# A change to a kernel

A Trainium2 kernel in raw Bass. Each change is traced through the code before it is run; then its result is given, and at the end why.

## The inputs

From the reference program:

~~~python
kernel_name = 'mk_adj_resnorm_d2_adj_r2_0d8848'
_drawn_inputs = setup_inputs
def setup_inputs(seed: int=0):
    np.random.seed(seed)
    _w = jnp.asarray
    def _rec_inputs():
        import jax
        import jax.numpy as jnp
        _gk = jax.random.key(seed)
        x = -0.0005207 + 1.001 * jax.random.normal(jax.random.fold_in(_gk, 1), (4096, 128), jnp.float32)
        _a = jax.random.bernoulli(jax.random.fold_in(_gk, 2), 0.00195312, (4096, 4096))
        _a = jnp.logical_or(_a, jnp.swapaxes(_a, -1, -2))
        _a = jnp.logical_or(_a, jnp.eye(4096, dtype=bool))
        _af = _a.astype(jnp.float32)
        _af = _af * jax.random.uniform(jax.random.fold_in(_gk, 3), (4096, 4096), jnp.float32, 0.05, 5.41998)
        adj = _af
        return (x, adj)
    x, adj = _rec_inputs()
    def _L0_gnn_setup():
        import jax, jax.numpy as jnp
        import numpy as np
        N = 4096
        C = 128
        key = jax.random.key(seed)
        k1, k2, k3 = jax.random.split(key, 3)
        x = jax.random.normal(k1, (N, C), dtype=jnp.float32)
        evals = jax.random.uniform(k2, (N,), dtype=jnp.float32)
        evecs = jax.random.normal(k3, (N, N), dtype=jnp.float32)
        t = jnp.ones((1,), dtype=jnp.float32)
        return {'x': x, 'evals': evals, 'evecs': evecs, 't': t}
    _L0_gnn_all = _L0_gnn_setup()
    _L0_gnn_in = {k: v for k, v in _L0_gnn_all.items() if k in ('evals', 't')}
    del _L0_gnn_all
    def _L1_gnn_setup():
        import jax, jax.numpy as jnp
        import numpy as np
        N = 4096
        F_IN = 128
        F_OUT = 128
        key = jax.random.key(seed)
        k1, k2, k3, k4 = jax.random.split(key, 4)
        x = jax.random.normal(k1, (N, F_IN), dtype=jnp.float32)
        adj = jax.random.uniform(k2, (N, N), dtype=jnp.float32)
        bound = 1.0 / np.sqrt(F_IN)
        W = jax.random.uniform(k3, (F_OUT, F_IN), minval=-bound, maxval=bound, dtype=jnp.float32)
        b = jax.random.uniform(k4, (F_OUT,), minval=-bound, maxval=bound, dtype=jnp.float32)
        return {'x': x, 'adj': adj, 'W': W, 'b': b}
    _L1_gnn_all = _L1_gnn_setup()
    _L1_gnn_in = {k: v for k, v in _L1_gnn_all.items() if k in ('W', 'b')}
    del _L1_gnn_all
    return {'x': x, 'adj': adj, 'L0_gnn_evals': _L0_gnn_in['evals'], 'L0_gnn_t': _L0_gnn_in['t'], 'L1_gnn_W': _L1_gnn_in['W'], 'L1_gnn_b': _L1_gnn_in['b']}
def setup_inputs(seed=0):
    import zlib
    import numpy as np
    out = dict(_drawn_inputs(seed))
    spreads = {}
    factors = {}
    for name, (base, spread) in spreads.items():
        noise = np.random.default_rng([zlib.crc32(name.encode()), seed]).standard_normal(out[name].shape)
        drawn = base * np.exp(spread * noise) if base else spread * noise
        out[name] = jnp.asarray(drawn.astype(out[name].dtype))
    for name, factor in factors.items():
        out[name] = (out[name] * factor).astype(out[name].dtype)
    return out
~~~

## The kernel

This version passes the check below. Lines that stand in the diff are not repeated here, as marked.

~~~python
import concourse.bass as bass
from concourse import mybir
from contextlib import ExitStack
def spectral_gcn_kernel(
    nc: bass.Bass,
    x: bass.AP,
    adj: bass.AP,
    adj_t: bass.AP,
    evals: bass.AP,
    t: bass.AP,
    w_t: bass.AP,
    b: bass.AP,
    out: bass.AP,
):
    fp32 = mybir.dt.float32
    fp32r = mybir.dt.float32r
    ALU = mybir.AluOpType
    ACT = mybir.ActivationFunctionType
    P = nc.NUM_PARTITIONS
    N, C = x.shape
    TILES = N // P
    BANKS = 8
# ... lines 23 to 39 stand in the diff
    with ctx:
        def sb(name, shape, dt=fp32):
            return ctx.enter_context(nc.sbuf_tensor(name, shape, dt))
# ... lines 43 to 56 stand in the diff
        evals_sb = sb("evals_sb", [P, TILES])
        t_sb = sb("t_sb", [P, 1])
        t_eff = sb("t_eff", [P, 1])
        decay = sb("decay", [P, TILES])
        coefs = sb("coefs", [P, TILES])
        row_parts = sb("row_parts", [P, TILES, HALVES])
        row_sum = sb("row_sum", [P, TILES])
        row_zero = sb("row_zero", [P, TILES])
        row_safe = sb("row_safe", [P, TILES])
        row_keep = sb("row_keep", [P, TILES])
        row_pow = sb("row_pow", [P, TILES])
        d_inv = sb("d_inv", [P, TILES])
        minus_half = sb("minus_half", [P, TILES])
        stats = sb("stats", [P, 2, GROUP, 6])
        moments = sb("moments", [P, 2, GROUP, 2])
        var_eps = sb("var_eps", [P, 2, GROUP])
        rstd = sb("rstd", [P, 2, GROUP])
# ... lines 74 to 82 stand in the diff
        stat_ready = sem("stat_ready")
        products_done = sem("products_done")
        constants_ready = sem("constants_ready")
        decay_step = sem("decay_step")
        coefs_ready = sem("coefs_ready")
        bank_done = sem("bank_done")
# ... lines 89 to 95 stand in the diff
        norm_step = sem("norm_step")
        var_ready = sem("var_ready")
        rstd_ready = sem("rstd_ready")
# ... lines 99 to 147 stand in the diff
            act.dma_start(t_sb[:, :], t.partition_broadcast(P)).then_inc(small_loaded, 16)
            act.dma_start(w_t_sb[:, :], w_t).then_inc(weights_loaded, 16)
# ... lines 150 to 171 stand in the diff
                for n, k in enumerate(turn_order(pas)):
# ... lines 173 to 215 stand in the diff
                pe.wait_ge(evacuated, c + 1)
                for m in range(GROUP):
                    cols = slice(m * P, (m + 1) * P)
                    if pas < 2:
                        mm = pe.transpose(psum[k][:, cols], evac[c % EVAC][:, cols], identity[:, :])
                    else:
                        mm = pe.matmul(psum[k][:, cols], evac[c % EVAC][:, cols], w_t_sb[:, :],
                                       start=True, stop=True)
                mm.then_inc(turned, 1)
            def last_products(pas):
                m = GROUP - 1
# ... lines 227 to 241 stand in the diff
                for n in range(BANKS - TURN_LAG, BANKS):
                    turn(pas, n)
            pe.wait_ge(constants_ready, 3)
# ... lines 245 to 255 stand in the diff
            pool.memset(minus_half[:, :], -0.5).then_inc(constants_ready, 1)
            pool.memset(identity[:, :], 0.0).then_inc(constants_ready, 1)
            pool.wait_ge(constants_ready, 2)
# ... lines 259 to 321 stand in the diff
        def _(dve):
            dve.wait_ge(small_loaded, 32)
# ... lines 324 to 338 stand in the diff
                steps[0] += 1
                dve.wait_ge(norm_step, steps[0])
            def row_stats(c, rows):
                s = c % 2
                for m in range(GROUP):
                    last = dve.bn_stats(stats[:, s, m, :], rows[:, m, :])
# ... lines 345 to 427 stand in the diff
    from concourse import mybir as _mybir
    from concourse.bass_utils import run_bass_kernel_spmd as _run
    x, adj = _np.asarray(inputs["x"]), _np.asarray(inputs["adj"])
    n, c = x.shape
    partitions = 128
    laid_out = {
        "x": x,
        "adj": adj,
        "adj_t": adj.T,
        "evals": _np.asarray(inputs["L0_gnn_evals"]).reshape(n // partitions, partitions).T,
        "t": _np.asarray(inputs["L0_gnn_t"]),
        "w_t": _np.asarray(inputs["L1_gnn_W"]).T,
        "b": _np.asarray(inputs["L1_gnn_b"]),
    }
    nc = _bacc.Bacc("TRN2", target_bir_lowering=False, num_devices=1)
    arrays, args = {}, []
    for name, a in laid_out.items():
        a = _np.ascontiguousarray(a)
        arrays[f"in_{name}_dram"] = a
        args.append(nc.dram_tensor(f"in_{name}_dram", a.shape, _mybir.dt.from_np(a.dtype), kind="ExternalInput").ap())
    args.append(nc.dram_tensor("out_0_dram", (n, c), _mybir.dt.float32, kind="ExternalOutput").ap())
    spectral_gcn_kernel(nc, *args)
    r = _run(nc, [arrays], core_ids=[0])
    return r.results[0]["out_0_dram"]
~~~

## The check

Each version is built for the chip and then run in the instruction-level simulator with its race detector on. The run must end, and the outputs must be finite and agree with the reference within bounds. A version can fail by a data race, a semaphore race, a deadlock, NaN or inf, wrong values, a read of memory that it has not written, or a refusal by the build. The simulator fills memory that was never written with NaN and refuses most reads of bytes that still belong to an earlier tile.

## Change 1, to the kernel above

~~~diff
--- before.py
+++ after.py
@@ -23,17 +23,19 @@
     BANK = N // BANKS
     GROUP = BANK // P
     GROUPS = TILES // GROUP
-    RAW = GROUP
+    RAW = 8
+    ROUNDS = TILES // RAW
     HALVES = 2
     HALF = N // HALVES
     HALF_BANKS = BANKS // HALVES
-    SPLIT = 4
+    UNITS = TILES * HALVES
+    HIGHS = 4
+    LOWS = 2
     STAT = GROUP
-    EVAC = 3
+    EVAC = 2
     TURN_LAG = 2
-    PEELED = BANKS // GROUP + 1
+    SPLITS_AT = (3, 7)
     EPS = 1e-5
-    LAST = TILES * HALVES
     x_v = x.rearrange("(t p) c -> p t c", p=P)
     out_v = out.rearrange("(t p) c -> p t c", p=P)
     ctx = ExitStack()
@@ -43,14 +45,13 @@
         def sem(name):
             return ctx.enter_context(nc.semaphore(name))
         raw = [sb(f"raw{s}", [P, N]) for s in range(RAW)]
-        high = [sb(f"high{s}", [P, HALF], fp32r) for s in range(SPLIT)]
-        low = [sb(f"low{s}", [P, HALF], fp32r) for s in range(SPLIT)]
+        high = [sb(f"high{s}", [P, HALF], fp32r) for s in range(HIGHS)]
+        low = [sb(f"low{s}", [P, HALF], fp32r) for s in range(LOWS)]
+        stat_row = sb("stat_row", [P, C])
         stat_high = [sb(f"stat_high{s}", [P, C], fp32r) for s in range(STAT)]
         stat_low = [sb(f"stat_low{s}", [P, C], fp32r) for s in range(STAT)]
         nodes = sb("nodes", [P, TILES, C])
-        scaled = sb("scaled", [P, TILES, C])
         evac = [sb(f"evac{s}", [P, BANK]) for s in range(EVAC)]
-        result = [sb(f"result{s}", [P, GROUP, C]) for s in range(2)]
         identity = sb("identity", [P, P])
         w_t_sb = sb("w_t_sb", [C, C])
         bias_row = sb("bias_row", [P, C])
@@ -74,9 +75,10 @@
         psum = [ctx.enter_context(nc.psum_tensor(f"bank{k}", [P, BANK], fp32)) for k in range(BANKS)]
         x_loaded = sem("x_loaded")
         x_rest_loaded = sem("x_rest_loaded")
-        half_loaded = sem("half_loaded")
+        x_back = [sem(f"x_back{s}") for s in range(2)]
         small_loaded = sem("small_loaded")
         weights_loaded = sem("weights_loaded")
+        half_loaded = sem("half_loaded")
         raw_loaded = [sem(f"raw_loaded{s}") for s in range(RAW)]
         high_ready = sem("high_ready")
         low_ready = sem("low_ready")
@@ -89,7 +91,6 @@
         evacuated = sem("evacuated")
         turned = sem("turned")
         bank_read = sem("bank_read")
-        scaled_ready = sem("scaled_ready")
         row_step = sem("row_step")
         row_pow_ready = sem("row_pow_ready")
         d_inv_ready = sem("d_inv_ready")
@@ -99,49 +100,47 @@
         normed = sem("normed")
         bias_added = sem("bias_added")
         result_ready = sem("result_ready")
-        stored = [sem(f"stored{s}") for s in range(2)]
+        stored = sem("stored")
         block = ctx.enter_context(nc.Block())
         def first_tile(pas):
             return RAW if pas == 1 else 0
-        def raw_round(pas, g):
-            return (g + 1, g + 1 + GROUPS, g + 2 * GROUPS)[pas]
         def turn_order(pas):
             first = first_tile(pas + 1) // GROUP
             return [first] + [k for k in range(BANKS) if k != first]
-        def groups(engine, start, end, body):
-            with engine.Fori(start, end) as g:
-                for m in range(GROUP):
-                    body(g, m)
+        def tiles_of(k):
+            return slice(k * GROUP, (k + 1) * GROUP)
+        def loop(engine, start, end, tiles, body):
+            with engine.Fori(start, end) as i:
+                for m in range(tiles):
+                    body(i, m, i * tiles + m)
+        def peeled(start, end, tiles, body):
+            for j in range(start, end):
+                body(j // tiles, j % tiles, j)
         @block.sync
         def _(sp):
-            def load(source, pas, g, m, row):
-                if not (pas == 0 and isinstance(g, int) and g == 0):
-                    sp.wait_ge(low_ready, (g * GROUP + (pas * TILES + m - RAW + 1)) * HALVES)
+            def load(source, pas, m, j, row):
+                sp.wait_ge(low_ready, (j + (pas * TILES - RAW + 1)) * HALVES)
                 sp.dma_start(raw[m][:, :], source[bass.ds(row, P), :]).then_inc(raw_loaded[m], 16)
-            sp.dma_start(nodes[:, 0:GROUP, :], x_v[:, 0:GROUP, :]).then_inc(x_loaded, 16)
+            sp.dma_start(nodes[:, tiles_of(0), :], x_v[:, tiles_of(0), :]).then_inc(x_loaded, 16)
             sp.dma_start(raw[0][:, 0:HALF], adj[0:P, 0:HALF]).then_inc(half_loaded, 16)
             sp.dma_start(raw[0][:, HALF:N], adj[0:P, HALF:N]).then_inc(raw_loaded[0], 16)
-            load(adj, 0, 0, 1, P)
-            sp.dma_start(nodes[:, GROUP:TILES, :], x_v[:, GROUP:TILES, :]).then_inc(x_rest_loaded, 16)
-            for m in range(2, GROUP):
-                load(adj, 0, 0, m, m * P)
-            with sp.Fori(1, GROUPS) as g:
-                for m in range(GROUP):
-                    load(adj, 0, g, m, (g * GROUP + m) * P)
-            with sp.Fori(0, GROUPS - 1) as g:
-                for m in range(GROUP):
-                    load(adj_t, 1, g, m, (g * GROUP + m + RAW) * P)
-            for m in range(GROUP):
-                load(adj_t, 1, GROUPS - 1, m, m * P)
-            with sp.Fori(1, GROUPS) as g:
-                for m in range(GROUP):
-                    load(adj_t, 2, g, m, (g * GROUP + m) * P)
+            for m in range(1, RAW):
+                if m == 3:
+                    sp.dma_start(nodes[:, GROUP:TILES, :], x_v[:, GROUP:TILES, :]).then_inc(x_rest_loaded, 16)
+                sp.dma_start(raw[m][:, :], adj[m * P:(m + 1) * P, :]).then_inc(raw_loaded[m], 16)
+            loop(sp, 1, ROUNDS, RAW, lambda i, m, j: load(adj, 0, m, j, j * P))
+            loop(sp, 0, ROUNDS - 1, RAW, lambda i, m, j: load(adj_t, 1, m, j, (j + RAW) * P))
+            for m in range(RAW):
+                load(adj_t, 1, m, TILES - RAW + m, m * P)
+            sp.wait_ge(stat_ready, 2 * TILES)
+            retained = slice(0, RAW)
+            sp.dma_start(nodes[:, retained, :], x_v[:, retained, :]).then_inc(x_back[0], 16)
+            sp.dma_start(nodes[:, RAW:TILES, :], x_v[:, RAW:TILES, :]).then_inc(x_back[1], 16)
+            loop(sp, 1, ROUNDS, RAW, lambda i, m, j: load(adj_t, 2, m, j, j * P))
             for k in range(BANKS):
                 sp.wait_ge(result_ready, k + 1)
-                sp.dma_start(out_v[:, k * GROUP:(k + 1) * GROUP, :], result[k % 2][:, :, :])\
-                    .then_inc(stored[k % 2], 16)
-            for s in range(2):
-                sp.wait_ge(stored[s], 16 * BANKS // 2)
+                sp.dma_start(out_v[:, tiles_of(k), :], nodes[:, tiles_of(k), :]).then_inc(stored, 16)
+            sp.wait_ge(stored, 16 * BANKS)
         @block.scalar
         def _(act):
             act.dma_start(evals_sb[:, :], evals).then_inc(small_loaded, 16)
@@ -150,22 +149,22 @@
             act.dma_start(bias_row[:, :], b.partition_broadcast(P)).then_inc(weights_loaded, 16)
             act.wait_ge(decay_step, 2)
             act.activation(coefs[:, :], decay[:, :], ACT.Exp).then_inc(coefs_ready, 1)
-            def split_high(pas, g, m):
-                very_first = pas == 0 and isinstance(g, int) and g == 0
+            def split_high(pas, i, m, j):
+                very_first = pas == 0 and isinstance(j, int)
+                filled = (1, 1 + ROUNDS, 2 * ROUNDS)[pas] + i
                 for h in range(HALVES):
-                    if very_first and m == 0 and h == 0:
+                    if very_first and j == 0 and h == 0:
                         act.wait_ge(half_loaded, 16)
                     else:
-                        act.wait_ge(raw_loaded[m], 16 * raw_round(pas, g))
-                    u = (g * GROUP + (pas * TILES + m)) * HALVES + h
-                    slot = (m * HALVES + h) % SPLIT
-                    if not (very_first and m * HALVES + h < SPLIT):
-                        act.wait_ge(products_done, u - (SPLIT - 1))
+                        act.wait_ge(raw_loaded[m], 16 * filled)
+                    slot = (m * HALVES + h) % HIGHS
+                    u = (j + pas * TILES) * HALVES + h
+                    if not (very_first and u < HIGHS):
+                        act.wait_ge(products_done, u - (HIGHS - 1))
                     piece = raw[m][:, h * HALF:(h + 1) * HALF]
                     if pas == 0:
                         act.activation(high[slot][:, :], piece, ACT.Copy,
-                                       accum_out=row_parts[:, bass.ds(g * GROUP + m, 1), h])\
-                            .then_inc(high_ready, 1)
+                                       accum_out=row_parts[:, bass.ds(j, 1), h]).then_inc(high_ready, 1)
                     else:
                         act.activation(high[slot][:, :], piece, ACT.Copy).then_inc(high_ready, 1)
             def evacuate(pas):
@@ -173,43 +172,41 @@
                     c = pas * BANKS + n
                     h, behind = divmod(n, HALF_BANKS)
                     if behind == HALF_BANKS - 1:
-                        act.wait_ge(products_done, (pas + 1) * LAST - HALVES + h + 1)
+                        act.wait_ge(products_done, (pas + 1) * UNITS - HALVES + h + 1)
                     else:
                         act.wait_ge(bank_done, (pas * HALVES + h) * (HALF_BANKS - 1) + behind + 1)
                     if c >= EVAC:
                         act.wait_ge(turned, c - EVAC + 1)
                     act.activation(evac[c % EVAC][:, :], psum[k][:, :], ACT.Copy).then_inc(evacuated, 1)
-            for m in range(GROUP):
-                split_high(0, 0, m)
-            groups(act, 1, GROUPS, lambda g, m: split_high(0, g, m))
+            peeled(0, RAW, RAW, lambda i, m, j: split_high(0, i, m, j))
+            loop(act, 1, ROUNDS, RAW, lambda i, m, j: split_high(0, i, m, j))
             for pas in (1, 2):
-                split_high(pas, 0, 0)
+                split_high(pas, 0, 0, 0)
                 evacuate(pas - 1)
-                for m in range(1, GROUP):
-                    split_high(pas, 0, m)
-                groups(act, 1, GROUPS, lambda g, m: split_high(pas, g, m))
+                peeled(1, RAW, RAW, lambda i, m, j: split_high(pas, i, m, j))
+                loop(act, 1, ROUNDS, RAW, lambda i, m, j: split_high(pas, i, m, j))
             evacuate(2)
         @block.tensor
         def _(pe):
             def product(k, stationary, part, start=False, stop=False):
                 cols = slice((k % HALF_BANKS) * BANK, (k % HALF_BANKS + 1) * BANK)
                 return pe.matmul(psum[k][:, :], stationary[:, :], part[:, cols], start=start, stop=stop)
-            def products(pas, g, m, first=False):
-                pe.wait_ge(stat_ready, g * GROUP + (pas * TILES + m + 1))
+            def products(pas, m, j, first=False):
+                pe.wait_ge(stat_ready, j + (pas * TILES + 1))
                 for h in range(HALVES):
-                    u = (g * GROUP + (pas * TILES + m)) * HALVES + h
-                    slot = (m * HALVES + h) % SPLIT
+                    u = (j + pas * TILES) * HALVES + h
+                    high_slot, low_slot = (m * HALVES + h) % HIGHS, (m * HALVES + h) % LOWS
                     banks = range(h * HALF_BANKS, (h + 1) * HALF_BANKS)
                     if first and pas:
                         pe.wait_ge(bank_read, (pas - 1) * BANKS + (h + 1) * HALF_BANKS)
                     pe.wait_ge(high_ready, u + 1)
                     for k in banks:
-                        product(k, stat_low[m], high[slot], start=first)
+                        product(k, stat_low[m], high[high_slot], start=first)
                     for k in banks:
-                        product(k, stat_high[m], high[slot])
+                        product(k, stat_high[m], high[high_slot])
                     pe.wait_ge(low_ready, u + 1)
                     for k in banks:
-                        mm = product(k, stat_high[m], low[slot])
+                        mm = product(k, stat_high[m], low[low_slot])
                     mm.then_inc(products_done, 1)
             def turn(pas, n):
                 k, c = turn_order(pas)[n], pas * BANKS + n
@@ -227,15 +224,15 @@
                 pe.wait_ge(stat_ready, (pas + 1) * TILES)
                 for n, k in enumerate(turn_order(pas)):
                     h = n // HALF_BANKS
-                    slot = (m * HALVES + h) % SPLIT
-                    u = (pas + 1) * LAST - HALVES + h
+                    high_slot, low_slot = (m * HALVES + h) % HIGHS, (m * HALVES + h) % LOWS
+                    u = (pas + 1) * UNITS - HALVES + h
                     if n % HALF_BANKS == 0:
                         pe.wait_ge(high_ready, u + 1)
-                    product(k, stat_low[m], high[slot])
-                    product(k, stat_high[m], high[slot])
+                    product(k, stat_low[m], high[high_slot])
+                    product(k, stat_high[m], high[high_slot])
                     if n % HALF_BANKS == 0:
                         pe.wait_ge(low_ready, u + 1)
-                    mm = product(k, stat_high[m], low[slot], stop=True)
+                    mm = product(k, stat_high[m], low[low_slot], stop=True)
                     mm.then_inc(products_done if n % HALF_BANKS == HALF_BANKS - 1 else bank_done, 1)
                     if n >= TURN_LAG:
                         turn(pas, n - TURN_LAG)
@@ -245,11 +242,9 @@
             for pas in range(3):
                 if pas == 2:
                     pe.wait_ge(weights_loaded, 32)
-                for m in range(GROUP):
-                    products(pas, 0, m, first=(m == 0))
-                groups(pe, 1, GROUPS - 1, lambda g, m: products(pas, g, m))
-                for m in range(GROUP - 1):
-                    products(pas, GROUPS - 1, m)
+                peeled(0, GROUP, GROUP, lambda i, m, j: products(pas, m, j, first=(j == 0)))
+                loop(pe, 1, GROUPS - 1, GROUP, lambda i, m, j: products(pas, m, j))
+                peeled(TILES - GROUP, TILES - 1, GROUP, lambda i, m, j: products(pas, m, j))
                 last_products(pas)
         @block.gpsimd
         def _(pool):
@@ -259,63 +254,67 @@
             pool.affine_select(out=identity[:, :], in_=identity[:, :], compare_op=ALU.not_equal, fill=1.0,
                                base=0, pattern=[[-1, P]], channel_multiplier=1)\
                 .then_inc(constants_ready, 1)
-            def split_stationary(pas, g, m):
-                source = nodes if pas == 0 else scaled
-                tile = g * GROUP + (m + first_tile(pas))
-                q = g * GROUP + (pas * TILES + m)
+            def split_stationary(pas, m, j):
+                q = j + pas * TILES
+                tile = j + first_tile(pas)
                 if isinstance(tile, int):
                     tile %= TILES
-                rows = source[:, bass.ds(tile, 1), :].rearrange("p a c -> p (a c)")
+                rows = nodes[:, bass.ds(tile, 1), :]
+                flat = rows.rearrange("p a c -> p (a c)")
                 pool.wait_ge(x_loaded, 16)
-                if not (pas == 0 and isinstance(g, int) and g == 0):
+                if not (isinstance(j, int) and q < STAT):
                     pool.wait_ge(products_done, (q - (STAT - 1)) * HALVES)
-                pool.tensor_copy(stat_high[m][:, :], rows)
+                if pas == 2:
+                    pool.tensor_tensor(stat_row[:, :].unsqueeze(1), rows,
+                                       d_inv[:, bass.ds(tile, 1)].unsqueeze(2).broadcast_to([P, 1, C]), ALU.mult)
+                    pool.drain()
+                    flat = stat_row[:, :]
+                pool.tensor_copy(stat_high[m][:, :], flat)
                 pool.drain()
-                pool.tensor_tensor(stat_low[m][:, :], rows, stat_high[m][:, :].bitcast(fp32), ALU.subtract)\
+                pool.tensor_tensor(stat_low[m][:, :], flat, stat_high[m][:, :].bitcast(fp32), ALU.subtract)\
                     .then_inc(stat_ready, 1)
             def rstds(c):
                 pool.wait_ge(var_ready, c + 1)
+                pool.tensor_scalar(var_eps[:, c % 2, :], moments[:, c % 2, :, 1], EPS, None, ALU.add)
+                pool.drain()
                 pool.tensor_tensor(rstd[:, c % 2, :], var_eps[:, c % 2, :], minus_half[:, 0:GROUP], ALU.pow)\
                     .then_inc(rstd_ready, 1)
-            def scale_rows(k):
-                tiles = slice(k * GROUP, (k + 1) * GROUP)
-                pool.wait_ge(normed, k + 1)
-                pool.tensor_tensor(scaled[:, tiles, :], nodes[:, tiles, :],
-                                   d_inv[:, tiles].unsqueeze(2).broadcast_to([P, GROUP, C]), ALU.mult)\
-                    .then_inc(scaled_ready, 1)
-                pool.wait_ge(scaled_ready, k + 1)
+            def add_bias(group):
+                pool.drain()
+                rows = nodes[:, bass.ds(group * GROUP, GROUP), :]
+                pool.tensor_tensor(rows, rows, bias_row[:, :].unsqueeze(1).broadcast_to([P, GROUP, C]), ALU.add)\
+                    .then_inc(bias_added, 1)
             pool.wait_ge(x_loaded, 16)
-            for m in range(GROUP):
-                split_stationary(0, 0, m)
+            peeled(0, GROUP, GROUP, lambda i, m, j: split_stationary(0, m, j))
             pool.wait_ge(x_rest_loaded, 16)
-            groups(pool, 1, GROUPS, lambda g, m: split_stationary(0, g, m))
+            loop(pool, 1, GROUPS, GROUP, lambda i, m, j: split_stationary(0, m, j))
             pool.wait_ge(bank_read, 1)
-            for m in range(GROUP):
-                split_stationary(1, 0, m)
+            peeled(0, GROUP, GROUP, lambda i, m, j: split_stationary(1, m, j))
             pool.wait_ge(row_step, 4)
             pool.tensor_tensor(row_pow[:, :], row_safe[:, :], minus_half[:, :], ALU.pow).then_inc(row_pow_ready, 1)
             pool.wait_ge(bank_read, BANKS)
-            groups(pool, 1, GROUPS - 1, lambda g, m: split_stationary(1, g, m))
-            for m in range(GROUP):
-                split_stationary(1, GROUPS - 1, m)
+            loop(pool, 1, GROUPS - RAW // GROUP, GROUP, lambda i, m, j: split_stationary(1, m, j))
+            peeled(TILES - RAW, TILES, GROUP, lambda i, m, j: split_stationary(1, m, j))
             pool.wait_ge(d_inv_ready, 1)
             rstds(0)
-            scale_rows(0)
-            for m in range(GROUP):
-                split_stationary(2, 0, m)
+            pool.wait_ge(normed, 1)
+            peeled(0, GROUP, GROUP, lambda i, m, j: split_stationary(2, m, j))
+            pool.wait_ge(weights_loaded, 32)
+            add_bias(0)
             for k in range(1, BANKS):
                 rstds(k)
-                scale_rows(k)
+                pool.wait_ge(normed, k + 1)
                 tile = k + GROUP - 1
-                split_stationary(2, tile // GROUP, tile % GROUP)
-            for tile in range(BANKS + GROUP - 1, PEELED * GROUP):
-                split_stationary(2, tile // GROUP, tile % GROUP)
-            pool.wait_ge(weights_loaded, 32)
-            for k in range(BANKS):
-                rows = nodes[:, k * GROUP:(k + 1) * GROUP, :]
-                pool.tensor_tensor(rows, rows, bias_row[:, :].unsqueeze(1).broadcast_to([P, GROUP, C]), ALU.add)\
-                    .then_inc(bias_added, 1)
-            groups(pool, PEELED, GROUPS, lambda g, m: split_stationary(2, g, m))
+                split_stationary(2, tile % GROUP, tile)
+                if tile % GROUP == GROUP - 1:
+                    add_bias(tile // GROUP)
+            start = (BANKS + GROUP - 1) // GROUP
+            peeled(BANKS + GROUP - 1, (start + 1) * GROUP, GROUP, lambda i, m, j: split_stationary(2, m, j))
+            add_bias(start)
+            with pool.Fori(start + 1, GROUPS) as i:
+                for m in range(GROUP):
+                    split_stationary(2, m, i * GROUP + m)
+                add_bias(i)
             for k in range(BANKS):
                 rstds(BANKS + k)
         @block.vector
@@ -324,15 +323,17 @@
             dve.tensor_scalar(t_eff[:, :], t_sb[:, :], 1e-8, -1.0, ALU.max, ALU.mult).then_inc(decay_step, 1)
             dve.wait_ge(decay_step, 1)
             dve.tensor_scalar(decay[:, :], evals_sb[:, :], t_eff[:, 0:1], None, ALU.mult).then_inc(decay_step, 1)
-            def split_low(pas, g, m, h):
-                u = (g * GROUP + (pas * TILES + m)) * HALVES + h
-                slot = (m * HALVES + h) % SPLIT
+            def split_low(pas, m, j, h):
+                u = (j + pas * TILES) * HALVES + h
+                high_slot, low_slot = (m * HALVES + h) % HIGHS, (m * HALVES + h) % LOWS
                 dve.wait_ge(high_ready, u + 1)
-                dve.tensor_tensor(low[slot][:, :], raw[m][:, h * HALF:(h + 1) * HALF],
-                                  high[slot][:, :].bitcast(fp32), ALU.subtract).then_inc(low_ready, 1)
-            def split_tile(pas, g, m):
+                if not (isinstance(j, int) and u < LOWS):
+                    dve.wait_ge(products_done, u - (LOWS - 1))
+                dve.tensor_tensor(low[low_slot][:, :], raw[m][:, h * HALF:(h + 1) * HALF],
+                                  high[high_slot][:, :].bitcast(fp32), ALU.subtract).then_inc(low_ready, 1)
+            def split_tile(pas, m, j):
                 for h in range(HALVES):
-                    split_low(pas, g, m, h)
+                    split_low(pas, m, j, h)
             steps = [0]
             def step_done(instruction):
                 instruction.then_inc(norm_step, 1)
@@ -345,83 +346,72 @@
                 step_done(last)
                 for m in range(GROUP):
                     last = dve.bn_aggr(moments[:, s, m, :], stats[:, s, m, :])
-                step_done(last)
-                dve.tensor_scalar(var_eps[:, s, :], moments[:, s, :, 1], EPS, None, ALU.add)\
-                    .then_inc(var_ready, 1)
-            def normalise(c, rows, to):
+                last.then_inc(var_ready, 1)
+            def normalise(c, rows):
                 s = c % 2
                 dve.wait_ge(rstd_ready, c + 1)
                 for m in range(GROUP):
-                    last = dve.tensor_scalar(to[:, m, :], rows[:, m, :], moments[:, s, m, 0:1],
+                    last = dve.tensor_scalar(rows[:, m, :], rows[:, m, :], moments[:, s, m, 0:1],
                                              rstd[:, s, m:m + 1], ALU.subtract, ALU.mult)
                 return last
             def bank(k):
                 return psum[k][:, :].rearrange("p (m c) -> p m c", m=GROUP)
-            def bank_tiles(k):
-                return slice(k * GROUP, (k + 1) * GROUP)
-            groups(dve, 0, GROUPS, lambda g, m: split_tile(0, g, m))
-            split_tile(1, 0, 0)
+            def node_rows(k):
+                return nodes[:, tiles_of(k), :]
+            peeled(0, RAW, RAW, lambda i, m, j: split_tile(0, m, j))
+            loop(dve, 1, ROUNDS, RAW, lambda i, m, j: split_tile(0, m, j))
             dve.wait_ge(coefs_ready, 1)
+            dve.wait_ge(stat_ready, TILES)
             for n, k in enumerate(turn_order(0)):
-                tiles = bank_tiles(k)
                 dve.wait_ge(turned, n + 1)
-                dve.tensor_tensor(scaled[:, tiles, :], bank(k),
-                                  coefs[:, tiles].unsqueeze(2).broadcast_to([P, GROUP, C]), ALU.mult)\
+                dve.tensor_tensor(node_rows(k), bank(k),
+                                  coefs[:, tiles_of(k)].unsqueeze(2).broadcast_to([P, GROUP, C]), ALU.mult)\
                     .then_inc(bank_read, 1)
-            for m in range(1, GROUP):
-                split_tile(1, 0, m)
+                if n in SPLITS_AT:
+                    split_low(1, 0, 0, SPLITS_AT.index(n))
+            peeled(1, RAW, RAW, lambda i, m, j: split_tile(1, m, j))
             dve.tensor_tensor(row_sum[:, :], row_parts[:, :, 0], row_parts[:, :, 1], ALU.add).then_inc(row_step, 1)
             dve.wait_ge(row_step, 1)
             dve.tensor_scalar(row_zero[:, :], row_sum[:, :], 0.0, None, ALU.is_equal).then_inc(row_step, 1)
             dve.tensor_scalar(row_keep[:, :], row_sum[:, :], 0.0, None, ALU.not_equal).then_inc(row_step, 1)
             dve.wait_ge(row_step, 3)
             dve.tensor_tensor(row_safe[:, :], row_sum[:, :], row_zero[:, :], ALU.add).then_inc(row_step, 1)
-            groups(dve, 1, GROUPS, lambda g, m: split_tile(1, g, m))
+            loop(dve, 1, ROUNDS, RAW, lambda i, m, j: split_tile(1, m, j))
             dve.wait_ge(row_pow_ready, 1)
             dve.tensor_tensor(d_inv[:, :], row_pow[:, :], row_keep[:, :], ALU.mult).then_inc(d_inv_ready, 1)
-            split_tile(2, 0, 0)
-            def add_bank(k):
-                rows = nodes[:, bank_tiles(k), :]
-                dve.wait_ge(turned, BANKS + k + 1)
-                dve.tensor_tensor(rows, bank(k), rows, ALU.add).then_inc(bank_read, 1)
-            add_bank(0)
-            dve.wait_ge(bank_read, BANKS + 1)
-            row_stats(0, nodes[:, bank_tiles(0), :])
-            for k in range(1, BANKS):
-                add_bank(k)
-                if k == 2:
-                    normalise(0, nodes[:, bank_tiles(0), :], nodes[:, bank_tiles(0), :]).then_inc(normed, 1)
+            dve.wait_ge(x_back[0], 16)
+            for n, k in enumerate(turn_order(1)):
+                if n == RAW // GROUP:
+                    dve.wait_ge(x_back[1], 16)
+                dve.wait_ge(turned, BANKS + n + 1)
+                dve.tensor_tensor(node_rows(k), bank(k), node_rows(k), ALU.add).then_inc(bank_read, 1)
+                if n == 0:
+                    dve.wait_ge(bank_read, BANKS + 1)
+                    row_stats(0, node_rows(0))
+                if n == 2:
+                    normalise(0, node_rows(0)).then_inc(normed, 1)
+                if n in SPLITS_AT:
+                    split_low(2, 0, 0, SPLITS_AT.index(n))
             dve.wait_ge(bank_read, 2 * BANKS)
-            for tile in range(1, PEELED * GROUP):
-                split_low(2, tile // GROUP, tile % GROUP, 0)
-                if tile < BANKS:
-                    row_stats(tile, nodes[:, bank_tiles(tile), :])
-                split_low(2, tile // GROUP, tile % GROUP, 1)
-                if tile < BANKS:
-                    rows = nodes[:, bank_tiles(tile), :]
-                    normalise(tile, rows, rows).then_inc(normed, 1)
-            groups(dve, PEELED, GROUPS, lambda g, m: split_tile(2, g, m))
-            def last_sums(k):
-                rows = scaled[:, bank_tiles(k), :]
-                dve.wait_ge(turned, 2 * BANKS + k + 1)
-                for m in range(GROUP):
-                    tile = k * GROUP + m
-                    last = dve.scalar_tensor_tensor(out=rows[:, m, :], in0=bank(k)[:, m, :],
-                                                    scalar=d_inv[:, tile:tile + 1], in1=nodes[:, tile, :],
-                                                    op0=ALU.mult, op1=ALU.add)
-                step_done(last)
-                row_stats(BANKS + k, rows)
-            def last_rows(k):
-                if k >= 2:
-                    dve.wait_ge(stored[k % 2], 16 * (k // 2))
-                normalise(BANKS + k, scaled[:, bank_tiles(k), :], result[k % 2][:, :, :])\
-                    .then_inc(result_ready, 1)
+            for j in range(1, BANKS):
+                split_low(2, j, j, 0)
+                row_stats(j, node_rows(j))
+                split_low(2, j, j, 1)
+                normalise(j, node_rows(j)).then_inc(normed, 1)
+            loop(dve, 1, ROUNDS, RAW, lambda i, m, j: split_tile(2, m, j))
             dve.wait_ge(bias_added, BANKS)
-            for k in range(BANKS):
-                last_sums(k)
+            for k in range(BANKS + 1):
+                if k < BANKS:
+                    dve.wait_ge(turned, 2 * BANKS + k + 1)
+                    for m in range(GROUP):
+                        tile = k * GROUP + m
+                        last = dve.scalar_tensor_tensor(out=nodes[:, tile, :], in0=bank(k)[:, m, :],
+                                                        scalar=d_inv[:, tile:tile + 1], in1=nodes[:, tile, :],
+                                                        op0=ALU.mult, op1=ALU.add)
+                    step_done(last)
+                    row_stats(BANKS + k, node_rows(k))
                 if k:
-                    last_rows(k - 1)
-            last_rows(BANKS - 1)
+                    normalise(BANKS + k - 1, node_rows(k - 1)).then_inc(result_ready, 1)
 def kernel(**inputs):
     import numpy as _np
     import concourse.bacc as _bacc
~~~

### Trace

1. Hunks in order.
 - Constants: RAW 4→8, ROUNDS=32/8=4, UNITS=64, HIGHS=4, LOWS=2, EVAC 3→2, SPLITS_AT=(3,7). With N=4096: TILES=32, BANKS=8, GROUP=4, GROUPS=8, HALF=2048.
 - Buffers: `raw` has 8 slots, `low` has 2; `stat_row` is new; `scaled` and `result` are gone.
 - Semaphores: `x_back[2]` is new, `scaled_ready` is gone, `stored` is single.
 - Helpers: `loop`/`peeled` replace `groups`; `raw_round` becomes `filled`.
 - sync: 8-slot loads, an x reload into `nodes`, stores from `nodes`.
 - scalar: slot and fill counts.
 - tensor: separate high and low slots.
 - gpsimd: stationary read from `nodes`, scaling by `d_inv` in pass 2, var_eps, bias per group.
 - vector: `split_low` gains a wait on `products_done`; spectral rows go into `nodes`; the order around the turns changes.

2. Space, per partition in bytes. raw 8×16384=131072; high 4×8192=32768; low 2×8192=16384; stat_row 512; stat_high and stat_low 4096; nodes 16384; evac 4096; identity, w_t and bias 1536. Sum 206848. Small tensors: evals, decay and coefs 384; t_sb and t_eff 8; row_parts 256; seven [P,32] tensors 896; stats 192; moments 64; var_eps and rstd 64. Sum 1864. Total 208712. The Trainium skill's page on SBUF gives about 208 KiB usable, 212992 bytes. It fits, with roughly 4 KiB over.

3. Fill counts. Pass 0 fills each raw slot 4 times, pass 1 fills it 4 more, and pass 2 reuses fill 8. `filled = (1, 1 + ROUNDS, 2 * ROUNDS)[pas] + i` gives 1..4, 5..8, 8..11. The retained tiles: the pass 1 tail loads rows `m * P` into slot m, which is what pass 2 tile m expects. These agree.

4. Raw reuse. `sp.wait_ge(low_ready, (j + (pas * TILES - RAW + 1)) * HALVES)`: pass 0, j=8 waits for 2, meaning tile 0's two lows; pass 1, j=0 waits for 50, tile 24; pass 2, j=31 waits for 176, global tile 87. Each low waits on its high, so both readers are finished. Closed.

5. High and low slots. The scalar engine's unit u waits `products_done >= u-3`, so unit u-4 is consumed. `split_low` waits `products_done >= u - (LOWS - 1)` = u-1, so units 0..u-2 are consumed and slot u%2 is free. PE uses m=j%4 and the vector engine m=j%8; (2m+h)%4 and %2 agree for both. Safe for memory. The wait is nevertheless a new edge from the vector engine to PE, and PE depends on gpsimd through `stat_ready`. The loops must be checked for a cycle.

6. Pass 0. Low u=63 waits for products_done 62, unit 61, tile 30. The gpsimd stationary q=31 waits for 56. Neither engine needs anything later from the vector engine, so pass 0 progresses. Before writing `nodes` the vector engine waits `stat_ready` 32, which covers all pass 0 reads of `nodes` and, through gpsimd's `x_rest_loaded` wait, the x loads.

7. Turns of pass 0. turn_order(0)=[2,0,1,3,...]. At n=3 the vector engine does `split_low(1, 0, 0, 0)`: u=64, needing products_done 63 and high_ready 65. The scalar engine issues `split_high(1, 0, 0, 0)` before `evacuate(0)`; its raw fill 5 waits only for low_ready 50. Turn 3 comes after product n=5, so 63 is reached. At n=7, u=65 needs 64, also reached. With EVAC=2, evacuation c waits for turned c-1, issued at product c in PE's order; no cycle there.

8. Start of pass 1 on gpsimd:
 `pool.wait_ge(bank_read, 1)`, then `peeled(0, GROUP, ...)`, i.e. stationaries j=0..3 (tiles 8..11, bank 2, the first one read). `stat_ready` reaches 36. Next on the same queue: `pool.wait_ge(row_step, 4)`. Only after that, `row_pow`, the wait for `bank_read` 8, and the loop that splits j=4 onward.

9. Same time on the vector engine: after the eight turns comes `peeled(1, RAW, RAW, lambda i, m, j: split_tile(1, m, j))`, now j=1..7, and only then `row_sum` with the first `row_step` increment, up to the fourth at `row_safe`. Can it pass j=7 with only four stationaries available?
 - j=1, u=66,67: wait products_done 65,66; units 64,65 are tile j=0. Met.
 - j=3, u=70,71: wait 69,70; units up to 69, tile j=2. Met.
 - j=4, u=72,73: wait 71,72; units 70,71, tile j=3. Met with stat_ready 36.
 - j=5, u=74: wait 73; unit 72 is tile j=4, h=0.

10. Unit 72 on PE: `pe.wait_ge(stat_ready, j + (pas * TILES + 1))` with j=4, pas=1 needs 37. `stat_ready` is incremented only at the end of `split_stationary`, on gpsimd, and stands at 36. Gpsimd is held at `row_step` 4. `row_step` is incremented only by the vector engine's four row instructions, which follow j=5 in its queue. The vector engine is held at products_done 73, and PE at stat_ready 37.
 The cycle is closed: gpsimd → vector → PE → gpsimd. No timing enters into it.

11. Can the new wait be skipped? `if not (isinstance(j, int) and u < LOWS)`: j is an int but u=74 is not below 2, so the wait is emitted. In the earlier code the vector engine did only m=1..3 before `row_sum`, and `split_low` had no product wait, so four stationaries were enough there. RAW=8 and LOWS=2 together make the cycle.

12. Remaining places, briefly. The x reload into `nodes` waits `stat_ready` 64, after every pass 1 read, and the adds wait x_back[0] and x_back[1] at n=2, covering tiles 8..31. `stat_row` is written with a drain before it is read. Var_eps is produced and drained on gpsimd. None of these is reached, since pass 1 stops at tile j=4.

13. Weighing. No race shows up among the accesses before that point, and the sizes fit. The hang is certain on every schedule: the vector engine at u=74 needs unit 72, unit 72 needs stationary 37, and that stands behind `row_step` 4, which the vector engine has yet to give. The forecast is a deadlock early in pass 1.

Verdict before the run: it deadlocks (chance of passing: 3 in 100).

### Result

The version deadlocked.

~~~text
DeadlockException: Deadlock detected!
simulate(): machine quiescent with 8 timeline(s) still parked — deadlock:
  Core 0: DVE waits for PE, PE waits for PL, PL waits for DVE.
  The program has branches, so an instruction said to be still to come may never run.
  Core 0: DVE is stuck at I-3168 (TensorTensor, kernel.py:332): products_done (Sem118) is 72 and must be >= 73. PE I-1706 (Matmult, kernel.py:193) would add 1, but comes 12 instructions after I-3919, where PE is stuck; 39 more instructions would add to it.
  Core 0: PE is stuck at I-3919 (FusedRegOps, just before kernel.py:193): stat_ready (Sem117) is 36 and must be >= 37. PL I-2572 (TensorTensor, kernel.py:274) would add 1, but comes 8 instructions after I-2547, where PL is stuck; 27 more instructions would add to it.
  Core 0: PL is stuck at I-2547 (TensorTensor, kernel.py:294): row_step (Sem126) is 0 and must be >= 4. DVE I-3184 (TensorTensor, kernel.py:373) would add 1, but comes 11 instructions after I-3168, where DVE is stuck; 3 more instructions would add to it.
  Core 0: SP is stuck at I-3849 (FusedRegOps, just before kernel.py:123): low_ready (Sem116) is 74 and must be >= 76. DVE I-3168 (TensorTensor, kernel.py:332) would add 1, but DVE is stuck at it; 53 more instructions would add to it.
  Core 0: ACT is stuck at I-771 (Activation, kernel.py:169): products_done (Sem118) is 72 and must be >= 73. PE I-1706 (Matmult, kernel.py:193) would add 1, but comes 12 instructions after I-3919, where PE is
~~~

## Trying a fix

Steps 9 and 10 found it: DVE at `products_done` 72 of 73, PE at `stat_ready` 36 of 37 and PL at `row_step` 0 of 4 form that cycle. The row instructions must precede the splits beyond the four stationaries available, so the `peeled` range is cut at `GROUP`.

~~~diff
--- before.py
+++ after.py
@@ -370,5 +370,5 @@
                 if n in SPLITS_AT:
                     split_low(1, 0, 0, SPLITS_AT.index(n))
-            peeled(1, RAW, RAW, lambda i, m, j: split_tile(1, m, j))
+            peeled(1, GROUP, RAW, lambda i, m, j: split_tile(1, m, j))
             dve.tensor_tensor(row_sum[:, :], row_parts[:, :, 0], row_parts[:, :, 1], ALU.add).then_inc(row_step, 1)
             dve.wait_ge(row_step, 1)
@@ -377,4 +377,5 @@
             dve.wait_ge(row_step, 3)
             dve.tensor_tensor(row_safe[:, :], row_sum[:, :], row_zero[:, :], ALU.add).then_inc(row_step, 1)
+            peeled(GROUP, RAW, RAW, lambda i, m, j: split_tile(1, m, j))
             loop(dve, 1, ROUNDS, RAW, lambda i, m, j: split_tile(1, m, j))
             dve.wait_ge(row_pow_ready, 1)
~~~

Tiles 1 to 3 need at most `products_done` 70, which four stationaries supply; then `row_step` reaches 4 and gpsimd goes on to stationary 37, needing only `products_done` 66. Slots and counts stay the same, and `row_parts` is complete after pass 0. Pass 2 recounts cleanly: at k=7 tile 10 needs `products_done` 142, within tile 6. A hidden race or fault in the code after tile 4 remains the risk. Chance of passing: 88 in 100.

The patched version failed with a data race.

~~~text
RaceCondition: Single-core race (core 0)
WRITE(stat_row) without proper synchronization with prior op READ(stat_row) which is Pool instruction #142, but this WRITE is only synchronized with Pool instructions through #141.
Prior Instruction I-2678 :  PL TensorTensor out=[dt.float32r@stat_low0_set:[[128, 128], [1, 128]]] in=[dt.float32@stat_row_set:[[128, 128], [1, 128]], dt.float32@stat_high0_set:[[128, 128], [1, 128]]] op=AluOpType.subtract  update:S[stat_ready]++1
Current Instruction I-2681 :  PL TensorTensor wait:S[products_done]>=124 out=[dt.float32@stat_row_set:[[128, 128], [1, 128]]] in=[dt.float32@nodes_set+128:[[4096, 128], [1, 128]], dt.float32@d_inv_set+1:[[32, 128], [1, 1], [0, 128]]] op=AluOpType.mult 
~~~

### A second try, on top of the first

The first fault is gone: the run is past it, in the pass 2 stationaries, where a race that the hang hid now shows. Both ends of it are Pool instructions on the single `stat_row`. I-2678 is the `subtract` of j=0 into `stat_low0`; I-2681 is the `ALU.mult` of j=1, with its wait of (65-3)*2=124 on `products_done`. The drain of j=0 stands before the `subtract`, and nothing orders the next `mult` after it: 124 counts PE's units 0 to 123, from before stationary 64. The change set this off by adding one scratch row rewritten for every tile. While one scratch row serves every tile, the repair must finish the previous reader before the write. A drain directly before the `mult` does so for the peeled calls and the `Fori` alike; `var_eps`, also Pool's, already has drains between its uses.

~~~diff
--- before.py
+++ after.py
@@ -266,4 +266,5 @@
                     pool.wait_ge(products_done, (q - (STAT - 1)) * HALVES)
                 if pas == 2:
+                    pool.drain()
                     pool.tensor_tensor(stat_row[:, :].unsqueeze(1), rows,
                                        d_inv[:, bass.ds(tile, 1)].unsqueeze(2).broadcast_to([P, 1, C]), ALU.mult)
~~~

The drain completes the `subtract` of the previous tile before `stat_row` is overwritten, in every pass 2 call. It waits only for earlier Pool instructions, so no count changes and no cycle between engines can arise. `stat_high` is rewritten four tiles later, with drains between, and `moments` and `rstd` are ordered by `var_ready` and `rstd_ready`. What remains is a further hidden race on `nodes` late in pass 2, or wrong values; neither shows in the recount. Chance of passing: 87 in 100.

The patched version passed the check.

The pass confirms both patches together, in the simulator; the patched version was not run on a chip. They cure both faults and keep the change.

"must precede the splits" in the first try is too strong: j=4 passes on four stationaries, and moving gpsimd's `row_step` wait behind its pass 1 loop is another place.

## Why change 1 failed

The rule comes from the code: each queue is in order, and the only increments that could meet each wait of the cycle stand behind another blocked wait. Before the change the vector engine's run of tiles ended with the fourth, the last that gpsimd had supplied.

A chip would hang too, since the Trainium skill's page on debugging hangs lists unsatisfiable semaphore waits as a cause; not run on a chip.

The second fault has its own rule: a scratch row may be rewritten only when its last reader is ordered before the write, and the check did not take the program order of the Pool queue for that. Before the change pass 2 read `scaled`, in which every tile has its own rows, written by `scale_rows` and waited for through `scaled_ready`, so no row was reused from tile to tile. For this fault the run shows only the check's refusal: both instructions start at partition 0, so by the Trainium skill's page on the GPSIMD engine the same core reads and then rewrites each partition of `stat_row`, and no wrong value on a chip was shown.

The trace in hindsight. The forecast of the deadlock was right, and steps 8 to 10 decided it. Step 11 is false in "RAW=8 and LOWS=2 together make the cycle". The longer peel is enough with four high slots: u=76 (j=6) needs `u - (HIGHS - 1)` = 73 products, so unit 72 as well, and split_low waits on that high. The message shows ACT parked at that same count. LOWS=2 only moves the vector engine's stop from j=6 to j=5.

Step 12's "`stat_row` is written with a drain before it is read" is true, but it leaves the next tile's overwrite unchecked against the earlier subtract. The first try's run failed at exactly that place, and the patched version mends it. The first try's "Pass 2 recounts cleanly" covered the counts of the waits and missed this reuse.

To carry over. When a change lengthens the run of tiles that one engine handles before signalling another, count how many tiles the waiting engine has supplied by then, and follow every slot-reuse wait in that run back to its supplier. For a scratch row that every tile rewrites, check the order from the last read to the next write as well as from the write to the read.
